# A change to a kernel

A Trainium2 kernel in raw Bass. Each change is traced through the code before it is run; then its result is given, and at the end why.

## The inputs

The reference program's inputs, by name, type and shape:

~~~text
x: float32 [8, 512, 256]
ctx_1024: float32 [8, 1601, 256]
L0_xattn_Wq: float32 [256, 256]
L0_xattn_bq: float32 [256]
L0_xattn_Wk: float32 [256, 256]
L0_xattn_bk: float32 [256]
L0_xattn_Wv: float32 [256, 256]
L0_xattn_bv: float32 [256]
L0_xattn_Wo: float32 [256, 256]
L0_xattn_bo: float32 [256]
L0_ffn_wq: float32 [256, 256]
L0_ffn_wk: float32 [256, 256]
L0_ffn_wv: float32 [256, 256]
L0_ffn_wo: float32 [256, 256]
L0_ffn_w_router: float32 [256, 8]
L0_ffn_wg: float32 [8, 256, 704]
L0_ffn_wu: float32 [8, 256, 704]
L0_ffn_wd: float32 [8, 704, 256]
L0_ffn_g1: float32 [256]
L0_ffn_g2: float32 [256]
~~~

## The kernel

This version passes the check below. Parts that the changes do not touch are left out, as marked.

~~~python
import concourse.bass as bass
from concourse import mybir
from contextlib import ExitStack
F32 = mybir.dt.float32
BF16 = mybir.dt.bfloat16
I32 = mybir.dt.int32
U32 = mybir.dt.uint32
ALU = mybir.AluOpType
ACT = mybir.ActivationFunctionType
AX = mybir.AxisListType
P = 128
DIM = 256
KC = DIM // P
HEADS = 16
HD = DIM // HEADS
GH = 4
GROUPS = HEADS // GH
GR = GH * HD
SEQ = 512
QT = SEQ // P
CTX = 1601
# ... lines 22 to 25 left out
HHALF = HIDDEN // 2
SCALE = HD ** -0.5
# ... lines 28 to 33 left out
SROWS = PAIRS * HD
MROWS = SROWS + 3
VW = 32
# ... lines 37 to 39 left out
    def sb(self, name, shape, dt=F32):
        return self.stack.enter_context(self.nc.sbuf_tensor(self.stage + name, shape, dt))
    def ps(self, name, shape, dt=F32):
        return self.stack.enter_context(self.nc.psum_tensor(self.stage + name, shape, dt))
    def sem(self, name):
        self.sems.append(self.stack.enter_context(self.nc.semaphore(self.stage + name)))
        return self.sems[-1]
# ... lines 47 to 50 left out
def prepare_weights(nc, w, keep):
    with ExitStack() as stack:
# ... lines 53 to 61 left out
        with nc.Block() as block:
# ... lines 63 to 68 left out
            def _(act):
# ... lines 70 to 72 left out
                for n in ("bv", "bo", "g2"):
# ... lines 74 to 80 left out
                for src, dst in (("wq", "wq_rot"), ("wk", "wk_rot")):
                    s = keep[src][:, :, :].rearrange("p c (h t d) -> p (c h) t d", t=2, d=HD // 2)
                    d = keep[dst][:, :, :].rearrange("p c (h t d) -> p (c h) t d", t=2, d=HD // 2)
                    nc.scalar.mul(d[:, :, 0, :], s[:, :, 1, :], -1.0)
                    last = nc.scalar.copy(d[:, :, 1, :], s[:, :, 0, :])
# ... lines 86 to 123 left out
class Norms:
# ... lines 125 to 135 left out
    def sums(self, nc, dve, rows, stats, mv):
        for t in range(QT):
            nc.vector.bn_stats(stats[:, t, :], rows[:, t, :])
        dve.drain()
# ... lines 140 to 142 left out
    def moments(self, nc, dve, rows):
        return self.sums(nc, dve, rows, self.stats, self.mv)
    def mean_square(self, nc, dve, rows):
        self.sums(nc, dve, rows, self.stats2, self.mv2)
        dve.drain()
        nc.vector.tensor_tensor(self.square[:, :], self.mv2[:, :, 0], self.mv2[:, :, 0], ALU.mult)
        dve.drain()
        return nc.vector.tensor_tensor(self.ms[:, :], self.square[:, :], self.mv2[:, :, 1], ALU.add)
def with_next(eng, batches, N, body, ahead=1):
    def at(b, c):
        return (b + c // N, c % N)
    with eng.Fori(0, batches - 1) as b:
        for c in range(N):
            body((b, c), at(b, c + ahead))
    for c in range(N):
        body((batches - 1, c), (batches - 1, c + ahead) if c + ahead < N else None)
def project_inputs(nc, ctx_in, x_in, k_parts, v_rows, q_parts, keep, batches):
    chunks = [(o, min(SEQ, CTX - o)) for o in range(0, CTX, SEQ)]
    CHUNKS = len(chunks)
    ITEMS = CHUNKS + 1
    N = 2 * ITEMS
    assert CHUNKS % 2 == 0 and batches % 2 == 0
    class Step:
        def __init__(self, at):
# ... lines 167 to 169 left out
            self.item = self.c % ITEMS
            self.tokens = self.item == CHUNKS
            self.row = self.pair * 2 + self.c // ITEMS
            self.start, self.size = (0, SEQ) if self.tokens else chunks[self.item]
            self.chunk = self.row * CHUNKS + self.item
        def tiles(self):
            return [(t, min(P, self.size - t * P)) for t in range(-(-self.size // P))]
    def steps(eng, body, ahead=1):
        with_next(eng, batches // 2, N, lambda now, later: body(Step(now), later and Step(later)), ahead)
    with ExitStack() as stack:
        p = Prog(nc, stack, "in_")
        rows = [p.sb(f"rows{i}", [P, QT, DIM]) for i in range(ITEMS)]
        normed = p.sb("x_normed", [P, QT, DIM])
        norm = Norms(p)
        xT = [p.sb(f"rowsT{i}", [P, KC, SEQ]) for i in range(2)]
# ... lines 185 to 191 stand in the diff
        rows_in = [p.sem(f"rows_in{i}") for i in range(ITEMS)]
        sent = [p.sem(f"sent{i}") for i in range(ITEMS)]
        v_sent = [p.sem(f"v_sent{i}") for i in range(2)]
# ... lines 195 to 200 left out
        v_done = p.sem("v_done")
        high_ready = p.sem("high_ready")
        v_ready = p.sem("v_ready")
# ... lines 204 to 210 stand in the diff
        with nc.Block() as block:
            @block.sync
            def _(sp):
                for s in v_sent:
# ... lines 215 to 217 left out
                def load(st):
                    source, length = (x_in, SEQ) if st.tokens else (ctx_in, CTX)
                    src = source[bass.ds(st.row * length + st.start, st.size), :]
                    if st.size >= P:
                        sp.dma_start(rows[st.item][:, 0:st.size // P, :], src.rearrange("(t p) d -> p t d", p=P))\
                          .then_inc(rows_in[st.item], 16)
                    else:
                        sp.dma_start(rows[st.item][0:st.size, 0, :], src).then_inc(rows_in[st.item], 16)
                def step(st, later):
# ... lines 227 to 231 left out
                        load(later)
                    if not st.tokens:
                        sp.wait_ge(v_ready, st.chunk + 2)
# ... lines 235 to 245 stand in the diff
                        sp.dma_start(dst[st.row, a, :, st.start:st.start + st.size]
                                     .rearrange("(c p) n -> p c n", p=P),
                                     parts[st.item][a][:, :, 0:st.size]).then_inc(sent[st.item], 16)
# ... lines 249 to 251 left out
                for s in v_sent:
                    sp.wait_ge(s, VSENT * (batches * (CHUNKS // 2) + 1))
                for s in sent:
                    sp.wait_ge(s, SENT * (batches + 1))
            @block.tensor
            def _(pe):
                pe.sem_inc(k_done, 2)
                def turn(st):
                    if st.tokens:
                        pe.wait_ge(norm_ready, st.row + 1)
                    else:
                        pe.wait_ge(rows_in[st.item], (st.row + 1) * 16)
                    pe.wait_ge(xT_ready, st.n + 1)
                    src = normed if st.tokens else rows[st.item]
                    for t, m in st.tiles():
                        for i in range(KC):
                            last = nc.tensor.transpose(ps_t[st.par][:, i, t * P:t * P + m],
                                                       src[0:m, t, i * P:(i + 1) * P], keep["ident"][0:m, 0:m])
                    last.then_inc(turned, 1)
                def step(st, later):
# ... lines 272 to 276 left out
                    for o in range(KC):
                        for i in range(KC):
                            last = nc.tensor.matmul(ps_k[:, o, 0:st.size], weights[:, i, o * P:(o + 1) * P],
                                                    xT[st.par][:, i, 0:st.size], start=(i == 0), stop=(i == KC - 1))
# ... lines 281 to 283 left out
                    pe.wait_ge(v_ready, st.chunk + 1)
                    for t, m in st.tiles():
                        for i in range(KC):
                            last = nc.tensor.matmul(ps_v[0:m, t, :], xT[st.par][:, i, t * P:t * P + m],
                                                    keep["WvT"][:, i, :], start=(i == 0), stop=(i == KC - 1))
                    last.then_inc(v_done, 1)
                turn(Step((0, 0)))
# ... lines 291 to 302 stand in the diff
                def copy(st):
                    dve.wait_ge(turned, st.n + 1)
                    dve.wait_ge(k_done, st.n + 1)
                    nc.vector.tensor_copy(xT[st.par][:, :, 0:st.size], ps_t[st.par][:, :, 0:st.size])\
                      .then_inc(xT_ready, 1)
                def moments(row):
                    dve.wait_ge(rows_in[CHUNKS], (row + 1) * 16)
                    norm.moments(nc, dve, rows[CHUNKS]).then_inc(mv_ready, 1)
                def normalise(row):
                    dve.wait_ge(std_ready, row + 1)
                    nc.vector.reciprocal(norm.rstd[:, :], norm.std[:, :])
                    dve.drain()
                    for t in range(QT):
                        last = nc.vector.tensor_scalar(normed[:, t, :], rows[CHUNKS][:, t, :], norm.mv[:, t, 0:1],
                                                       norm.rstd[:, t:t + 1], ALU.subtract, ALU.mult)
                    last.then_inc(norm_ready, 1)
                def take_v(st):
# ... lines 320 to 328 stand in the diff
                        copy(later)
                    dve.wait_ge(high_ready, st.n + 2)
                    dve.wait_ge(low_ready, st.n + 1)
                    nc.vector.tensor_tensor(rest[st.par][:, :, 0:st.size], full[st.par][:, :, 0:st.size],
                                            parts[st.item][0][:, :, 0:st.size], ALU.subtract).then_inc(rest_ready, 1)
                    if not st.tokens:
                        take_v(st)
                    if st.item == 0:
                        moments(st.row)
                    if st.item == 1:
                        normalise(st.row)
                copy(Step((0, 0)))
                steps(dve, step)
            @block.scalar
            def _(act):
                act.sem_inc(high_ready, 1)
                def step(st, later):
                    act.wait_ge(k_done, st.n + 3)
                    act.wait_ge(rest_ready, st.n + 1)
                    act.wait_ge(sent[st.item], (st.row + 1) * SENT)
                    bias, scale = (keep["bq"], SCALE) if st.tokens else (keep["bk"], 1.0)
                    for i in range(KC):
                        for dst in (full[st.par], parts[st.item][0]):
                            last = nc.scalar.activation(dst[:, i, 0:st.size], ps_k[:, i, 0:st.size], ACT.Identity,
                                                        bias=bias[:, i:i + 1], scale=scale)
                    last.then_inc(high_ready, 1)
                    if st.item == 0:
# ... lines 356 to 360 left out
            def _(pool):
                pool.sem_inc(low_ready, 2)
                def step(st, later):
                    mid, low = parts[st.item][1:]
                    pool.wait_ge(rest_ready, st.n + 3)
                    pool.sem_inc(pool_turn, 1)
                    nc.gpsimd.tensor_copy(mid[:, :, 0:st.size], rest[st.par][:, :, 0:st.size]).then_inc(mid_ready, 1)
                    pool.wait_ge(mid_ready, st.n + 1)
                    nc.gpsimd.tensor_tensor(low[:, :, 0:st.size], rest[st.par][:, :, 0:st.size],
                                            mid[:, :, 0:st.size], ALU.subtract).then_inc(low_ready, 1)
                steps(pool, step)
        p.clear()
def attention(nc, q_parts, k_parts, v_rows, out_rows, kv, causal, keep, units, beside=None):
    tiles = [(t, min(P, kv - t * P)) for t in range(-(-kv // P))]
    NT = len(tiles)
    STEPS = NT * GH
    RING = 8
    LAG = 5
    BUFS = 4
    VBUFS = 4 if causal else 2
    if causal:
        pieces = [(j, q, [(0, (q + 1) * P)]) for j in range(GH) for q in range(QT)]
        PIECES = 1
    else:
        span = -(-kv // 4)
        starts = [min(i * (kv // 4), kv - span) for i in range(4)]
        pieces = [(j, q, [(s, span) for s in starts[h * 2:h * 2 + 2]])
                  for j in range(GH) for q in range(QT) for h in range(2)]
# ... lines 389 to 395 left out
    assert EARLY > KT and (units - 4) % 4 == 0
    with ExitStack() as stack:
# ... lines 398 to 404 stand in the diff
        nm_rest = p.sb("neg_max_rest", [P, GH * QT])
        nm_parts = p.sb("neg_max_parts", [P, P // (GH * QT), GH * QT], BF16)
        nm_rows = p.sb("neg_max_rows", [3 * GH * QT, P], BF16)
# ... lines 408 to 411 left out
        ones_set = p.sem("ones_set")
        kq_in = [p.sem(f"kq_in{i}") for i in range(BUFS)]
        v_in = [p.sem(f"v_in{i}") for i in range(VBUFS)]
# ... lines 415 to 423 left out
        m_read = p.sem("m_read")
        pool_turn = p.sem("pool_turn")
# ... lines 426 to 432 stand in the diff
            return next(d for d in range(1, 6) if bank_of_step[(s - d) % STEPS] == bank_of_step[s])
        class Unit:
            def __init__(self, i, r):
                self.i, self.r = i, r
                self.n = i * 4 + r
# ... lines 438 to 444 stand in the diff
            def next(self, d):
                return Unit(self.i, self.r + d)
# ... lines 447 to 470 left out
        with nc.Block() as block:
            @block.sync
            def _(sp):
                def load_kq(v):
                    for r in range(PAIRS):
                        sp.dma_start(kp[v.buf][r * HD:(r + 1) * HD, :, :],
                                     k_parts[v.batch, K_PARTS[r], v.rows, :].rearrange("(j d) n -> d j n", d=HD))\
                          .then_inc(kq_in[v.buf], 16)
                        sp.dma_start(qp[v.buf][r * HD:(r + 1) * HD, :, :],
# ... lines 480 to 492 stand in the diff
                def unit(u, after, before=True):
                    if after >= VBUFS - 1:
                        if before:
                            sp.wait_ge(pv_done, u.n * STEPS + RING)
                        load_v(u.next(VBUFS - 1))
# ... lines 498 to 507 left out
                for r in range(VBUFS - 1):
# ... lines 509 to 519 left out
            def _(pe):
                pe.sem_inc(st_done, RING)
                pe.sem_inc(pv_done, RING)
                def maxima(what, v, k):
                    if what in ("piece", "piece0"):
                        j, q, spans = pieces[k]
                        bank = bank_of(v, k) if what == "piece" else k % 2
                        if k == 0:
                            pe.wait_ge(kq_in[v.buf], v.loads(BUFS) * KQ)
# ... lines 529 to 545 left out
                def scores(u, s):
                    t, j = s // GH, s % GH
                    rows = tiles[t][1]
                    q0 = t * P if causal else 0
                    pe.wait_ge(exp_done, u.n * STEPS + s - bank_age(s) + 4)
                    mm = nc.tensor.matmul(ps_st[bank_of_step[s]][0:rows, q0:SEQ], kp[u.buf][0:MROWS, j, t * P:t * P + rows],
                                          qp[u.buf][0:MROWS, j, q0:SEQ], start=True, stop=not causal)
                    if causal:
                        mm = nc.tensor.matmul(ps_st[bank_of_step[s]][0:rows, q0:q0 + P], keep["ident_b"][:, :],
                                              keep["mask_kv_b"][:, :], start=False, stop=True)
                    mm.then_inc(st_done, 1)
                def products(u, t):
                    rows = tiles[t][1]
                    q0 = t * P if causal else 0
                    if t == 0:
                        pe.wait_ge(v_in[u.vbuf], u.loads(VBUFS) * VLOADS)
                        pe.wait_ge(o_read, u.n + 1)
# ... lines 563 to 569 stand in the diff
                    todo = in_order(u, after)
                    pe.wait_ge(m_rows_in, (u.n + 1) * 16 + 1)
                    for s in range(STEPS):
# ... lines 573 to 575 left out
                        if s % GH == GH - 1:
                            if s >= GH:
                                products(u, s // GH - 1)
                            elif before:
                                products(u.next(-1), NT - 1)
                        while todo and (todo[0][0] < s + 1 or s == STEPS - 1):
# ... lines 582 to 588 stand in the diff
                        unit(Unit(i, r), 3)
                for r in range(1, 4):
                    unit(Unit(units // 4 - 1, r), 3 - r)
                products(Unit(units // 4 - 1, 3), NT - 1)
# ... lines 593 to 619 left out
                for r in range(1, 4):
                    unit(Unit(units // 4 - 1, r), 3 - r)
            @block.gpsimd
            def _(pool):
# ... lines 624 to 631 stand in the diff
                    def link(ins):
                        done[0] += 1
                        ins.then_inc(m_step, 1)
# ... lines 635 to 656 left out
            def _(act):
# ... lines 658 to 661 left out
                def exponential(u, s):
                    t = s // GH
                    rows = tiles[t][1]
# ... lines 665 to 667 left out
                    nc.scalar.activation(pr[0:rows, (u.odd * STEPS + s) % RING, q0:SEQ],
                                         ps_st[bank_of_step[s]][0:rows, q0:SEQ], ACT.Exp).then_inc(exp_done, 1)
                def copy_max(v, last):
                    act.wait_ge(s_done, (v.n + 1) * SLOTS + (0 if last else KT))
                    act.wait_ge(m_rows_in, v.n * 16 + 1)
                    nc.scalar.copy(nm_rows[:, :], ps_s[bank_of_max(v, last)][0:3 * GH * QT, 0, 0:P // 2]
# ... lines 674 to 678 left out
                def take_out(u):
                    act.wait_ge(pv_done, (u.n + 1) * STEPS + RING)
                    act.wait_ge(o_sent[u.odd], u.loads(2) * 16)
                    nc.scalar.copy(ob[u.odd][:, :], ps_o[:, :]).then_inc(o_read, 1)
# ... lines 683 to 702 left out
def invert_denominators(nc, out_rows, inverse, own, units):
    n = units * GH
    with ExitStack() as stack:
# ... lines 706 to 711 left out
        with nc.Block() as block:
            @block.sync
            def _(sp):
                src = out_rows.rearrange("u (j w) n -> u j w n", w=VW)[:, :, HD, :].rearrange("u j n -> (u j) n")
                sp.dma_start(den[:, :], src).then_inc(den_in, 16)
# ... lines 717 to 724 left out
def load_attention_out(eng, out_rows, inverse, oT, inv, b, arrived):
    for c in range(KC):
        for u in range(GROUPS // KC):
            src = out_rows[b * GROUPS + (c * (GROUPS // KC) + u), :, :].rearrange("(j w) n -> j w n", w=VW)
            eng.dma_start(oT[u * GR:(u + 1) * GR, c, :], src[:, 0:HD, :]).then_inc(arrived, 16)
        heads = HEADS // KC
        src = inverse[bass.ds(b * HEADS + c * heads, heads), :].unsqueeze(1).broadcast_to([heads, HD, SEQ])
        eng.dma_start(inv[:, c, :], src).then_inc(arrived, 16)
ATT_LOADS = 16 * (GROUPS + KC)
def project_self(nc, x_in, out_rows, inverse, x1_rows, h0_rows, q_parts, k_parts, v_rows, keep, batches):
    with ExitStack() as stack:
# ... lines 736 to 738 left out
        on = p.sb("o_normed", [P, KC, SEQ])
# ... lines 740 to 745 left out
        xT = p.sb("xT", [P, KC, SEQ])
        t1 = [p.sb(f"rope_cos{w}", [P, KC, SEQ]) for w in range(2)]
        t2 = [p.sb(f"rope_sin{w}", [P, KC, SEQ]) for w in range(2)]
# ... lines 749 to 755 stand in the diff
        ps_b = p.ps("ps_b", [P, KC, SEQ])
        att_in = p.sem("att_in")
        x_came = p.sem("x_came")
# ... lines 759 to 777 left out
        low_ready = [p.sem(f"low_ready{w}") for w in range(2)]
        sent = [p.sem(f"sent{w}") for w in range(2)]
        v_done = p.sem("v_done")
# ... lines 781 to 787 stand in the diff
            def _(sp):
                def load(b):
                    sp.wait_ge(on_ready, b + 1)
# ... lines 791 to 794 left out
                def store_rows(b):
                    sp.wait_ge(h0_ready, b + 1)
                    for src, dst in ((x1, x1_rows), (h0, h0_rows)):
                        sp.dma_start(dst[bass.ds(b * SEQ, SEQ), :].rearrange("(t p) d -> p t d", p=P), src[:, :, :])\
# ... lines 799 to 806 left out
                def store_k(b):
                    store_parts(1, b)
# ... lines 809 to 815 stand in the diff
                sp.sem_inc(rows_sent, 32)
                turns(sp, batches, ((0, load), (4, store_k), (3, store_v), (2, store_rows), (3, store_q)))
                for i in range(2):
                    sp.wait_ge(sent[i], SENT * (batches + 1))
                sp.wait_ge(v_sent, 16 * (batches + 1))
                sp.wait_ge(rows_sent, 32 * (batches + 1))
            @block.tensor
            def _(pe):
# ... lines 824 to 830 left out
                def turn_rows(b):
                    pe.wait_ge(xr_ready, b + 2)
                    pe.wait_ge(v_ready, b + 1)
                    for t in range(QT):
                        for i in range(KC):
                            last = nc.tensor.transpose(ps_t[:, i, t * P:(t + 1) * P], xr[:, t, i * P:(i + 1) * P],
# ... lines 837 to 851 left out
                def v_product(b):
                    for t in range(QT):
                        for i in range(KC):
                            last = nc.tensor.matmul(ps_t[:, t // 2, t % 2 * DIM:(t % 2 + 1) * DIM],
                                                    xT[:, i, t * P:(t + 1) * P],
                                                    keep["wv"][:, i, :], start=(i == 0), stop=(i == KC - 1))
                    last.then_inc(v_done, 1)
                turns(pe, batches, ((1, turn_rows), (0, out_product), (1, q_products), (1, v_product),
# ... lines 860 to 868 stand in the diff
                    dve.wait_ge(att_in, (b + 1) * ATT_LOADS)
                    nc.vector.tensor_tensor(on[:, :, :], oT[:, :, :], inv[:, :, :], ALU.mult).then_inc(on_ready, 1)
                def residual(b):
# ... lines 872 to 874 left out
                    nc.vector.tensor_tensor(x1[:, :, :], ps_o[:, :, :], xb[:, :, :], ALU.add).then_inc(x1_ready, 1)
                    dve.drain()
                    norm.moments(nc, dve, x1).then_inc(mv_ready, 1)
                def layer_norm(b):
                    dve.wait_ge(std_ready, b + 1)
                    nc.vector.reciprocal(norm.rstd[:, :], norm.std[:, :])
                    dve.drain()
# ... lines 882 to 886 left out
                    dve.drain()
# ... lines 888 to 904 left out
                turns(dve, batches, ((3, lambda b: subtract_high(1, b)), (1, residual), (0, divide),
# ... lines 906 to 908 left out
            def _(act):
                act.sem_inc(xr_ready, 1)
                act.sem_inc(v_ready, 1)
# ... lines 912 to 924 left out
                def take_turned(b):
                    act.wait_ge(turned, b + 1)
                    for i in range(KC):
                        last = nc.scalar.activation(xT[:, i, :], ps_t[:, i, :], ACT.Copy, scale=keep["g1"][:, i:i + 1])
                    last.then_inc(xT_ready, 1)
# ... lines 930 to 940 stand in the diff
                    nc.scalar.copy(parts[w][0][:, :, :], full[w][:, :, :]).then_inc(hi_ready[w], 1)
# ... lines 942 to 948 stand in the diff
            @block.gpsimd
            def _(pool):
                for s in (*full_ready, *low_ready, xb_ready):
                    pool.sem_inc(s, 1)
                def add_bias(b):
                    pool.wait_ge(x_came, (b + 1) * 16)
                    pool.wait_ge(x1_ready, b + 1)
                    for t in range(QT):
                        last = nc.gpsimd.tensor_tensor(xb[:, t, :], x[:, t, :], keep["bo"][:, :], ALU.add)
                    last.then_inc(xb_ready, 1)
                def add_and_split(w, b):
                    pool.wait_ge(rope_read, b * 2 + w + 2)
                    pool.wait_ge(rest_ready[w], b + 1)
                    nc.gpsimd.tensor_tensor(full[w][:, :, :], t1[w][:, :, :], t2[w][:, :, :], ALU.add)\
# ... lines 963 to 966 left out
                turns(pool, batches, ((3, lambda b: add_and_split(1, b)), (0, add_bias),
                                      (2, lambda b: add_and_split(0, b))))
        p.clear()
def finish_self(nc, out_rows, inverse, x1_rows, h0_rows, y_rows, hn_rows, keep, batches):
    logits = keep["logits"]
    with ExitStack() as stack:
# ... lines 973 to 975 left out
        on = p.sb("o_normed", [P, KC, SEQ])
# ... lines 977 to 985 left out
        ps_t = p.ps("ps_t", [P, KC, SEQ])
# ... lines 987 to 1004 left out
        with nc.Block() as block:
            @block.sync
            def _(sp):
# ... lines 1008 to 1010 left out
                def load_rows(b):
                    sp.wait_ge(y_ready, b + 1)
                    for src, dst in ((x1_rows, x1), (h0_rows, h0)):
                        sp.dma_start(dst[:, :, :], src[bass.ds(b * SEQ, SEQ), :].rearrange("(t p) d -> p t d", p=P))\
                          .then_inc(rows_in, 16)
                turns(sp, batches, ((1, load_rows), (0, load_attention)))
            @block.tensor
            def _(pe):
# ... lines 1019 to 1026 left out
                def turn_rows(b):
                    pe.wait_ge(hn_ready, b + 2)
                    for t in range(QT):
                        for i in range(KC):
                            last = nc.tensor.transpose(ps_t[:, i, t * P:(t + 1) * P], hn[:, t, i * P:(i + 1) * P],
# ... lines 1032 to 1041 left out
                turns(pe, batches, ((2, turn_rows), (0, out_product), (2, router)))
            @block.vector
            def _(dve):
# ... lines 1045 to 1049 left out
                def residual(b):
# ... lines 1051 to 1054 left out
                    nc.vector.tensor_tensor(h[:, :, :], ps_o[:, :, :], h0[:, :, :], ALU.add).then_inc(h_ready, 1)
# ... lines 1056 to 1064 left out
                turns(dve, batches, ((1, residual), (0, divide), (1, mean_square), (1, rms_inverse),
                                     (3, take_logits)))
            @block.scalar
            def _(act):
# ... lines 1069 to 1079 left out
                def take_turned(b):
                    act.wait_ge(turned, b + 2)
                    nc.scalar.copy(hT[:, :, :], ps_t[:, :, :]).then_inc(hT_ready, 1)
# ... lines 1083 to 1092 left out
                turns(act, batches, ((2, take_turned), (0, root_mean_square), (0, scale_rows), (0, store_y),
                                     (1, store_normed)))
                act.wait_ge(y_sent, 16 * (batches + 1))
                act.wait_ge(hn_sent, 16 * (batches + 1))
            @block.gpsimd
            def _(pool):
                pool.sem_inc(y_ready, 1)
                pool.sem_inc(hn_ready, 1)
                def add(b):
                    pool.wait_ge(h_ready, b + 1)
                    pool.wait_ge(y_sent, (b + 1) * 16)
                    nc.gpsimd.tensor_tensor(y[:, :, :], x1[:, :, :], h[:, :, :], ALU.add).then_inc(y_ready, 1)
# ... lines 1105 to 1111 left out
                turns(pool, batches, ((0, add), (0, weigh)))
        p.clear()
def route(nc, keep, tokens):
# ... lines 1115 to 1118 left out
    with ExitStack() as stack:
# ... lines 1120 to 1149 left out
        with nc.Block() as block:
            @block.vector
            def _(dve):
                def tt(out, a, b, op):
                    nc.vector.tensor_tensor(out, a, b, op)
                    dve.drain()
                def reduce(out, a, op):
                    nc.vector.tensor_reduce(out, a, AX.X, op)
                    dve.drain()
# ... lines 1159 to 1163 left out
                reduce(row[:, :], probs[:, :, :], ALU.add)
                nc.vector.reciprocal(left[:, :], row[:, :])
                dve.drain()
                tt(probs[:, :, :], probs[:, :, :], over_e(left[:, :]), ALU.mult)
                for k, pick in enumerate((first, second)):
# ... lines 1169 to 1173 left out
                    if k == 0:
                        nc.vector.scalar_tensor_tensor(out=probs[:, :, :], in0=pick[:, :, :], scalar=-2.0,
                                                       in1=probs[:, :, :], op0=ALU.mult, op1=ALU.add)
                        dve.drain()
                nc.vector.tensor_tensor(chosen[:, :, :], first[:, :, :], second[:, :, :], ALU.add)\
                  .then_inc(chosen_ready, 1)
                tt(row[:, :], top[0][:, :], top[1][:, :], ALU.add)
                nc.vector.reciprocal(left[:, :], row[:, :])
                dve.drain()
# ... lines 1183 to 1186 left out
                dve.drain()
                src, step = 0, 1
                while step < T:
                    a, b = run[src], run[1 - src]
                    nc.vector.tensor_copy(b[:, 0:step, :], a[:, 0:step, :])
                    tt(b[:, step:T, :], a[:, step:T, :], a[:, 0:T - step, :], ALU.add)
                    src, step = 1 - src, step * 2
                total = run[src]
# ... lines 1195 to 1197 left out
                reduce(used[:, :], compare[:, :, 0:n], ALU.add)
                tt(pairs[:, :, :], used[:, :].unsqueeze(1).broadcast_to([P, E, E]),
                   keep["lt8"][:, :].rearrange("p (a b) -> p a b", b=E), ALU.mult)
                reduce(begin[:, :], pairs[:, :, :], ALU.add)
                tt(end[:, :], begin[:, :], used[:, :], ALU.add)
                tt(tile_cmp[:, 0:TILES, :], over_e(keep["iota_tile"][:, 0:TILES], TILES),
                   end[:, :].unsqueeze(1).broadcast_to([P, TILES, E]), ALU.is_ge)
                reduce(tile_f[:, 0:TILES], tile_cmp[:, 0:TILES, :], ALU.add)
                nc.vector.tensor_scalar(expert[:, 0:TILES], tile_f[:, 0:TILES], E - 1.0, None, ALU.min)
                tt(place[:, :, :], total[:, :, :], ps_total[:, :, :], ALU.subtract)
                tt(place[:, :, :], place[:, :, :], ps_rank[:, :, :], ALU.add)
                nc.vector.scalar_tensor_tensor(out=place[:, :, :], in0=begin[:, :].unsqueeze(1).broadcast_to([P, T, E]),
                                               scalar=float(P), in1=place[:, :, :], op0=ALU.mult, op1=ALU.add)
                dve.drain()
# ... lines 1212 to 1229 left out
def scatter_rows(nc, hn_rows, in_sorted, wd, keep, tokens):
    T = tokens // P
    slots = keep["slots"]
    D = 4
    CH = -(-HHALF // P)
    with ExitStack() as stack:
        p = Prog(nc, stack, "scat_")
        rows = [[p.sb(f"token_rows{g}{k}", [P, DIM]) for k in range(D)] for g in range(2)]
# ... lines 1238 to 1244 left out
        with nc.Block() as block:
# ... lines 1246 to 1255 left out
            def _(act):
                full, rest = HHALF // P, HHALF % P
                with act.Fori(0, EXPERTS) as e:
                    for half in range(2):
                        src = wd[bass.ds(e, 1), half * HHALF:(half + 1) * HHALF, :].rearrange("e r n -> (e r) n")
                        at = (e * 2 + half) * (CH * DIM)
                        act.dma_start(keep["wd_sb"][:, bass.ds(at, full * DIM)].rearrange("p (c n) -> p c n", n=DIM),
                                      src[0:full * P, :].rearrange("(c p) n -> p c n", p=P)).then_inc(wd_in, 16)
                        act.dma_start(keep["wd_sb"][0:rest, bass.ds(at + full * DIM, DIM)],
                                      src[full * P:HHALF, :]).then_inc(wd_in, 16)
# ... lines 1266 to 1273 left out
            def _(pool):
# ... lines 1275 to 1277 left out
                def scatter(i, g):
# ... lines 1279 to 1281 left out
                    for k in range(D):
                        for c in range(2):
                            pool.indirect_dma_start(
                                out=in_sorted,
                                out_offset=bass.IndirectOffsetOnAxis(ap=index[g][:, c, k:k + 1], axis=0),
                                in_=rows[g][k][:, :], in_offset=None).then_inc(gone[g], 16)
# ... lines 1288 to 1297 left out
def experts(nc, in_sorted, out_sorted, keep, tiles):
# ... lines 1299 to 1301 left out
    with ExitStack() as stack:
        p = Prog(nc, stack, "moe_")
        rows = [p.sb(f"rows{i}", [P, DIM]) for i in range(2)]
# ... lines 1305 to 1342 left out
        with nc.Block() as block:
            @block.sync
            def _(sp):
# ... lines 1346 to 1348 left out
                def load(t):
                    sp.wait_ge(turned, t.n + 1)
                    sp.dma_start(rows[t.par][:, :], in_sorted[bass.ds(t.n * P, P), :]).then_inc(rows_in[t.par], 16)
# ... lines 1352 to 1365 left out
            def _(pe):
# ... lines 1367 to 1373 left out
                def turn_rows(t):
                    pe.wait_ge(rows_in[t.par], (t.turn + 1) * 16)
                    pe.wait_ge(xT_ready, t.n + 1)
                    for i in range(KC):
                        last = nc.tensor.transpose(ps_x[:, i, :], rows[t.par][:, i * P:(i + 1) * P],
# ... lines 1379 to 1429 left out
            def _(act):
                act.sem_inc(xT_ready, 1)
                act.sem_inc(y_ready, 1)
                def turned_rows(t):
                    act.wait_ge(turned, t.n + 3)
                    nc.scalar.copy(xT[t.par][:, :, :], ps_x[:, :, :]).then_inc(xT_ready, 1)
# ... lines 1436 to 1439 left out
                def result(t):
                    act.wait_ge(down_done, t.n + 2)
                    act.wait_ge(sent[t.par], (t.turn + 1) * 16)
                    nc.scalar.copy(y[t.par][:, :], ps_y[:, :]).then_inc(y_ready, 1)
# ... lines 1444 to 1481 left out
def combine(nc, out_sorted, y_rows, out, keep, tokens):
    T = tokens // P
    slots, weights = keep["slots"], keep["pair_weights"]
    D = 4
    with ExitStack() as stack:
# ... lines 1487 to 1498 left out
        with nc.Block() as block:
# ... lines 1500 to 1533 left out
            def _(dve):
# ... lines 1535 to 1538 left out
                def add(i, g):
                    dve.wait_ge(y_in[g], (i + 1) * 16)
                    for k in range(D):
                        dve.wait_ge(got[g][k], (i + 1) * 32)
                        nc.vector.scalar_tensor_tensor(out=y[g][:, k, :], in0=r[g][k][0][:, :],
                                                       scalar=wt[g][:, 0, k:k + 1], in1=y[g][:, k, :],
                                                       op0=ALU.mult, op1=ALU.add).then_inc(half_summed, 1)
                        dve.wait_ge(half_summed, (i * 2 + g) * D + k + 1)
                        last = nc.vector.scalar_tensor_tensor(out=y[g][:, k, :], in0=r[g][k][1][:, :],
                                                              scalar=wt[g][:, 1, k:k + 1], in1=y[g][:, k, :],
                                                              op0=ALU.mult, op1=ALU.add)
# ... lines 1550 to 1553 left out
                with dve.Fori(0, T // (2 * D) - 1) as i:
                    for g in range(2):
                        add(i, g)
                        prepare(i + 1, g)
                for g in range(2):
                    add(T // (2 * D) - 1, g)
# ... lines 1560 to 1563 left out
def shape_constants():
# ... lines 1565 to 1568 left out
    inv_freq = 1.0 / 10000.0 ** (np.arange(0, HD, 2, dtype=np.float32) / HD)
    angle = np.einsum("i,j->ij", t, inv_freq.astype(np.float32)).astype(np.float32)
    cos = np.tile(np.cos(angle).T, (P // (HD // 2), 1)).astype(np.float32)
    sin = np.tile(np.sin(angle).T, (P // (HD // 2), 1)).astype(np.float32)
# ... lines 1573 to 1615 left out
KEEP_SHAPES = {"WqT": 0, "WkT": 0, "WvT": 0, "WoT": 0, "wq": 0, "wk": 0, "wv": 0, "wo": 0, "wq_rot": 0, "wk_rot": 0}
def build(nc, a, out, batches=8):
    units = batches * GROUPS
# ... lines 1619 to 1630 stand in the diff
    x1_rows = dram("x1_rows", [tokens, DIM])
    h0_rows = dram("h0_rows", [tokens, DIM])
    y_rows = dram("y_rows", [tokens, DIM])
    hn_rows = dram("hn_rows", [tokens, DIM])
    tiles = 2 * tokens // P + EXPERTS
    in_sorted = dram("in_sorted", [tiles * P, DIM])
    out_sorted = dram("out_sorted", [(tiles - 1) * P, DIM])
    with ExitStack() as stack:
        p = Prog(nc, stack, "top_")
        keep = {n: p.sb(f"keep_{n}", [P, KC, DIM]) for n in KEEP_SHAPES}
# ... lines 1641 to 1645 left out
        for n, w in (("bq", KC), ("bk", KC), ("g1", KC), ("bv", DIM), ("bo", DIM), ("g2", DIM), ("ln_eps", 1),
# ... lines 1647 to 1652 left out
        project_inputs(nc, a["ctx"], a["x"], k_parts, v_rows, q_parts, keep, batches)
        with ExitStack() as zeros_stack:
            z, beside = zeros_beside(nc, in_sorted, zeros_stack, tiles, units)
            attention(nc, q_parts, k_parts, v_rows, out_rows, CTX, False, keep, units, beside)
            z.clear()
        invert_denominators(nc, out_rows, inverse, False, units)
        project_self(nc, a["x"], out_rows, inverse, x1_rows, h0_rows, q2_parts, k2_parts, v2_rows, keep, batches)
        beside = gate_up_beside(nc, a, keep, p, units)
        attention(nc, q2_parts, k2_parts, v2_rows, out2_rows, SEQ, True, keep, units, beside)
# ... lines 1662 to 1666 left out
        finish_self(nc, out2_rows, inverse2, x1_rows, h0_rows, y_rows, hn_rows, keep, batches)
# ... lines 1668 to 1673 left out
WEIGHTS = {n: f"L0_xattn_{n}" for n in ("Wq", "bq", "Wk", "bk", "Wv", "bv", "Wo", "bo")}
# ... lines 1675 to 1681 left out
    data = {"x": x.reshape(-1, DIM), "ctx": _np.ascontiguousarray(inputs["ctx_1024"]).reshape(-1, DIM)}
# ... lines 1683 to 1693 left out
~~~

## The check

Each version is built for the chip and then run in the instruction-level simulator with its race detector on. The run must end, and the outputs must be finite and agree with the reference within bounds. A version can fail by a data race, a semaphore race, a deadlock, NaN or inf, wrong values, a read of memory that it has not written, or a refusal by the build. The simulator fills memory that was never written with NaN and refuses most reads of bytes that still belong to an earlier tile.

## Change 1, to the kernel above

~~~diff
--- before.py
+++ after.py
@@ -185,7 +185,7 @@
         full = [p.sb(f"full{i}", [P, KC, SEQ]) for i in range(2)]
         rest = [p.sb(f"rest{i}", [P, KC, SEQ]) for i in range(2)]
         parts = [[p.sb(f"part{i}{a}", [P, KC, SEQ], BF16) for a in range(3)] for i in range(ITEMS)]
-        vpad = [p.sb(f"v_pad{i}", [P, QT, HEADS, VW]) for i in range(2)]
+        vb = [p.sb(f"v_biased{i}", [P, QT, DIM]) for i in range(2)]
         ps_t = [p.ps(f"ps_t{i}", [P, KC, SEQ]) for i in range(2)]
         ps_k = p.ps("ps_k", [P, KC, SEQ])
         ps_v = p.ps("ps_v", [P, QT, DIM])
@@ -204,7 +204,6 @@
         rest_ready = p.sem("rest_ready")
         mid_ready = p.sem("mid_ready")
         low_ready = p.sem("low_ready")
-        pads = p.sem("pads")
         pool_turn = p.sem("pool_turn")
         SENT = 16 * 3
         VSENT = 16
@@ -235,11 +234,9 @@
                         dst = v_rows[st.row, st.start:st.start + st.size, :]
                         if st.size >= P:
                             sp.dma_start(dst.rearrange("(t p) v -> p t v", p=P),
-                                         vpad[st.item % 2][:, 0:st.size // P, :, :]
-                                         .rearrange("p t h v -> p t (h v)")).then_inc(v_sent[st.item % 2], 16)
+                                         vb[st.item % 2][:, 0:st.size // P, :]).then_inc(v_sent[st.item % 2], 16)
                         else:
-                            sp.dma_start(dst, vpad[st.item % 2][0:st.size, 0, :, :]
-                                         .rearrange("p h v -> p (h v)")).then_inc(v_sent[st.item % 2], 16)
+                            sp.dma_start(dst, vb[st.item % 2][0:st.size, 0, :]).then_inc(v_sent[st.item % 2], 16)
                     sp.wait_ge(low_ready, st.n + 3)
                     dst = q_parts if st.tokens else k_parts
                     for a in range(3):
@@ -291,12 +288,6 @@
                 steps(pe, step)
             @block.vector
             def _(dve):
-                for i in range(2):
-                    nc.vector.memset(vpad[i][:, :, :, HD:VW], 0.0).then_inc(pads, 1)
-                dve.wait_ge(pads, 2)
-                for i in range(2):
-                    nc.vector.memset(vpad[i][:, :, :, HD:HD + 1], 1.0).then_inc(pads, 1)
-                dve.wait_ge(pads, 4)
                 dve.sem_inc(xT_ready, 2)
                 dve.sem_inc(v_ready, 1)
                 dve.sem_inc(rest_ready, 2)
@@ -320,9 +311,8 @@
                     dve.wait_ge(v_done, st.chunk + 1)
                     dve.wait_ge(v_sent[st.item % 2], (st.row * (CHUNKS // 2) + st.item // 2 + 1) * VSENT)
                     for t, m in st.tiles():
-                        last = nc.vector.tensor_tensor(vpad[st.item % 2][0:m, t, :, 0:HD],
-                                                       ps_v[0:m, t, :].rearrange("p (h d) -> p h d", d=HD),
-                                                       keep["bv"][0:m, :].rearrange("p (h d) -> p h d", d=HD), ALU.add)
+                        last = nc.vector.tensor_tensor(vb[st.item % 2][0:m, t, :], ps_v[0:m, t, :], keep["bv"][0:m, :],
+                                                       ALU.add)
                     last.then_inc(v_ready, 1)
                 def step(st, later):
                     if later:
@@ -398,7 +388,7 @@
         p = Prog(nc, stack, "att_self_" if causal else "att_cross_")
         kp = [p.sb(f"k_pack{i}", [P, GH, kv], BF16) for i in range(BUFS)]
         qp = [p.sb(f"q_pack{i}", [P, GH, SEQ], BF16) for i in range(BUFS)]
-        va = [p.sb(f"v_tiles{i}", [P, NT, GH * VW]) for i in range(VBUFS)]
+        va = [p.sb(f"v_tiles{i}", [P, NT, GH, VW]) for i in range(VBUFS)]
         pr = p.sb("probs", [P, RING, SEQ])
         nmax = [p.sb(f"neg_max{i}", [P, GH * QT, PIECES]) for i in range(2)]
         nm = p.sb("neg_max_merged", [P, GH * QT])
@@ -426,7 +416,7 @@
         o_read = p.sem("o_read")
         o_sent = [p.sem(f"o_sent{i}") for i in range(2)]
         KQ = 16 * 2 * PAIRS
-        VLOADS = 16 * ((1 if kv >= P else 0) + (1 if kv % P else 0))
+        VLOADS = 16 * GH * ((1 if kv >= P else 0) + (1 if kv % P else 0))
         bank_of_step = [s % 3 for s in range(STEPS - 1)] + [1]
         assert STEPS % 3 == 1
         def bank_age(s):
@@ -438,7 +428,7 @@
                 self.batch = i + r // GROUPS
                 g = r % GROUPS
                 self.rows = slice(g * GR, (g + 1) * GR)
-                self.columns = slice(g * GH * VW, (g + 1) * GH * VW)
+                self.columns = slice(g * GR, (g + 1) * GR)
                 self.odd = r % 2
                 self.buf = r % BUFS
                 self.vbuf = r % VBUFS
@@ -480,13 +470,15 @@
                                      q_parts[v.batch, Q_PARTS[r], v.rows, :].rearrange("(j d) n -> d j n", d=HD))\
                           .then_inc(kq_in[v.buf], 16)
                 def load_v(v):
-                    if kv >= P:
-                        sp.dma_start(va[v.vbuf][:, 0:kv // P, :],
-                                     v_rows[v.batch, 0:kv // P * P, v.columns].rearrange("(t p) v -> p t v", p=P))\
-                          .then_inc(v_in[v.vbuf], 16)
-                    if kv % P:
-                        sp.dma_start(va[v.vbuf][0:kv % P, kv // P, :], v_rows[v.batch, kv // P * P:kv, v.columns])\
-                          .then_inc(v_in[v.vbuf], 16)
+                    for j in range(GH):
+                        src = v_rows[v.batch, :, v.columns.start + j * HD:v.columns.start + (j + 1) * HD]
+                        if kv >= P:
+                            sp.dma_start(va[v.vbuf][:, 0:kv // P, j, 0:HD],
+                                         src[0:kv // P * P, :].rearrange("(t p) v -> p t v", p=P))\
+                              .then_inc(v_in[v.vbuf], 16)
+                        if kv % P:
+                            sp.dma_start(va[v.vbuf][0:kv % P, kv // P, j, 0:HD], src[kv // P * P:kv, :])\
+                              .then_inc(v_in[v.vbuf], 16)
                 def send_out(v):
                     sp.wait_ge(o_read, v.n + 2)
                     sp.dma_start(out_rows[v.n, :, :], ob[v.odd][:, :]).then_inc(o_sent[v.odd], 16)
@@ -563,7 +555,7 @@
                     pe.wait_ge(exp_done, u.n * STEPS + t * GH + GH - 1 + 4)
                     for j in range(GH):
                         nc.tensor.matmul(ps_o[j * VW:(j + 1) * VW, q0:SEQ],
-                                         va[u.vbuf][0:rows, t, j * VW:(j + 1) * VW],
+                                         va[u.vbuf][0:rows, t, j, :],
                                          pr[0:rows, (u.odd * STEPS + t * GH + j) % RING, q0:SEQ],
                                          start=(t == 0), stop=(t == NT - 1)).then_inc(pv_done, 1)
                 def unit(u, after, before=True):
@@ -582,7 +574,7 @@
                             maxima(*todo.pop(0)[1:])
                 for event in before_all():
                     maxima(*event[1:])
-                pe.wait_ge(ones_set, BUFS + 1)
+                pe.wait_ge(ones_set, BUFS + 2 * VBUFS + 1)
                 unit(Unit(0, 0), units - 1, False)
                 with pe.Fori(0, units // 4 - 1) as i:
                     for r in range(1, 5):
@@ -624,8 +616,12 @@
                 for k in range(BUFS):
                     nc.gpsimd.memset(kp[k][SROWS:MROWS, :, :], 1.0).then_inc(ones_set, 1)
                 pool.wait_ge(ones_set, BUFS)
+                for k in range(VBUFS):
+                    nc.gpsimd.memset(va[k][:, :, :, HD + 1:VW], 0.0).then_inc(ones_set, 1)
+                    nc.gpsimd.memset(va[k][:, :, :, HD:HD + 1], 1.0).then_inc(ones_set, 1)
+                pool.wait_ge(ones_set, BUFS + 2 * VBUFS)
                 nc.gpsimd.memset(nm_parts[:, 3:, :], 0.0).then_inc(ones_set, 1)
-                pool.wait_ge(ones_set, BUFS + 1)
+                pool.wait_ge(ones_set, BUFS + 2 * VBUFS + 1)
                 LINKS = 3
                 def split(v):
                     done = [0]
@@ -749,7 +745,7 @@
         full = [p.sb(f"roped{w}", [P, KC, SEQ]) for w in range(2)]
         rest = [p.sb(f"roped_rest{w}", [P, KC, SEQ]) for w in range(2)]
         parts = [[p.sb(f"roped_part{w}{a}", [P, KC, SEQ], BF16) for a in range(3)] for w in range(2)]
-        vpad = p.sb("v_pad", [P, QT, HEADS, VW])
+        vs = p.sb("v_rows", [P, QT, DIM])
         ps_o = p.ps("ps_o", [P, QT, DIM])
         ps_t = p.ps("ps_t", [P, KC, SEQ])
         ps_a = p.ps("ps_a", [P, KC, SEQ])
@@ -781,7 +777,6 @@
         v_ready = p.sem("v_ready")
         rows_sent = p.sem("rows_sent")
         v_sent = p.sem("v_sent")
-        pads = p.sem("pads")
         SENT = 16 * 3
         with nc.Block() as block:
             @block.sync
@@ -809,7 +804,7 @@
                 def store_v(b):
                     sp.wait_ge(v_ready, b + 2)
                     sp.dma_start(v_rows[b, :, :].rearrange("(t p) v -> p t v", p=P),
-                                 vpad[:, :, :, :].rearrange("p t h v -> p t (h v)")).then_inc(v_sent, 16)
+                                 vs[:, :, :]).then_inc(v_sent, 16)
                 for i in range(2):
                     sp.sem_inc(sent[i], SENT)
                 sp.sem_inc(v_sent, 16)
@@ -860,9 +855,6 @@
                                     (1, k_products)))
             @block.vector
             def _(dve):
-                nc.vector.memset(vpad[:, :, :, HD:VW], 0.0)
-                dve.drain()
-                nc.vector.memset(vpad[:, :, :, HD:HD + 1], 1.0).then_inc(pads, 1)
                 for s in (on_ready, x1_ready, rope_read, *rest_ready):
                     dve.sem_inc(s, 1)
                 def divide(b):
@@ -930,11 +922,8 @@
                 def take_v(b):
                     act.wait_ge(v_done, b + 1)
                     act.wait_ge(v_sent, (b + 1) * 16)
-                    for t in range(QT):
-                        last = nc.scalar.copy(vpad[:, t, :, 0:HD],
-                                              ps_t[:, t // 2, t % 2 * DIM:(t % 2 + 1) * DIM]
-                                              .rearrange("p (h d) -> p h d", d=HD))
-                    last.then_inc(v_ready, 1)
+                    nc.scalar.copy(vs[:, :, :].rearrange("p (c t) d -> p c (t d)", c=KC), ps_t[:, :, :])\
+                      .then_inc(v_ready, 1)
                 def high(w, b):
                     act.wait_ge(full_ready[w], b + 2)
                     act.wait_ge(sent[w], (b + 1) * SENT)
@@ -942,7 +931,6 @@
                 def middle(w, b):
                     act.wait_ge(rest_ready[w], b + 2)
                     nc.scalar.copy(parts[w][1][:, :, :], rest[w][:, :, :]).then_inc(mid_ready[w], 1)
-                act.wait_ge(pads, 1)
                 turns(act, batches, ((1, take_turned), (2, lambda b: high(1, b)), (0, deviation),
                                      (2, lambda b: middle(1, b)), (1, take_v), (1, lambda b: high(0, b)),
                                      (0, root_mean_square), (0, scale_rows), (1, lambda b: middle(0, b))))
@@ -1619,12 +1607,12 @@
     dram = lambda name, shape, dt=F32: nc.dram_tensor(name, shape, dt, kind="Internal").ap()
     k_parts = dram("k_parts", [batches, 3, DIM, CTX], BF16)
     q_parts = dram("q_parts", [batches, 3, DIM, SEQ], BF16)
-    v_rows = dram("v_rows", [batches, CTX, HEADS * VW])
+    v_rows = dram("v_rows", [batches, CTX, DIM])
     out_rows = dram("out_rows", [units, P, SEQ])
     inverse = dram("inverse", [units * GH, SEQ])
     k2_parts = dram("k2_parts", [batches, 3, DIM, SEQ], BF16)
     q2_parts = dram("q2_parts", [batches, 3, DIM, SEQ], BF16)
-    v2_rows = dram("v2_rows", [batches, SEQ, HEADS * VW])
+    v2_rows = dram("v2_rows", [batches, SEQ, DIM])
     out2_rows = dram("out2_rows", [units, P, SEQ])
     inverse2 = dram("inverse2", [units * GH, SEQ])
     tokens = batches * SEQ
~~~

### Trace

1. Hunks in order.
- project_inputs: `vpad` [P,QT,HEADS,VW] becomes `vb` [P,QT,DIM]; semaphore `pads` removed.
- SP stores `vb` to `v_rows`, still one DMA per step on `v_sent`.
- DVE pad memsets and two `pads` waits removed; `take_v` writes `vb[0:m, t, :]`.
- attention: `va` becomes [P,NT,GH,VW]; `VLOADS` multiplied by GH; `columns` steps by GR.
- `load_v` issues one or two DMAs per head into `va[..., j, 0:HD]` on `v_in`.
- `products` reads `va[0:rows, t, j, :]`; PE's `ones_set` wait raised.
- Pool adds two memsets per `va` buffer and new `ones_set` waits.
- project_self: `vpad` becomes `vs`; `pads` removed; `store_v` reads `vs`; DVE memsets removed; `take_v` is one copy; `act.wait_ge(pads, 1)` removed.
- build: `v_rows` and `v2_rows` narrow to DIM columns.

2. Numbers. HD=16, GH=4, GR=64, GROUPS=4, VW=32, QT=4, KC=2. Cross: kv=1601=12·128+65, NT=13, VBUFS=2. Causal: kv=512, NT=4, VBUFS=4. `va` holds NT·128 floats as before; `vb` and `vs` shrink from 8 KiB to 4 KiB per partition.

3. `vb` in project_inputs. Chunk sizes are 512, 512, 512, 65. Does the store read unwritten bytes? For 512, `take_v` writes `vb[0:128, t, :]` for t=0..3 and the store reads `[:, 0:4, :]`. For 65, it writes `[0:65, 0, :]` and the store reads `[0:65, 0, :]`. Both match. All three operands are [m,256] fp32, one of them in PSUM, which VectorE allows. The store waits `v_ready >= st.chunk + 2`: primed 1, chunk 0 raises it to 2. Reuse waits `v_sent[item % 2]` at 16 for row 0 item 0 and 32 for item 2, one DMA of 16 per step with VSENT=16.

4. Waits lost in project_inputs. `dve.wait_ge(pads, 2)` and `(pads, 4)` ordered the memsets against each other and against the store that read pad columns. No pad columns remain in `vb`, and the primings `dve.sem_inc(xT_ready, 2)` and the rest now come first without depending on them.

5. `load_v` indices. Group g, head j reads columns g·64+j·16 to +16: g=0,j=0 gives 0:16; g=3,j=3 gives 240:256, inside DIM. Head h sat at `(h d)` columns h·16 in `ps_v`, and h=4g+j agrees with `self.rows`. Cross: destination `[:, 0:12, j, 0:16]` is [128,12,16]; source rows 0:1536 rearranged is [128,12,16]. Tail: `[0:65, 12, j, 0:16]` against `src[1536:1601]`, [65,16]. The SBUF side takes partitions from dim 0 only, and the last dim is a contiguous 64-byte run.

6. Descriptor count. The Trainium skill, "DMA: Bandwidth & Descriptors", limits one SP-issued DMA to 65,535 descriptors per engine. The large load has 128·12=1536 runs and the tail has 65, far under it.

7. `v_in` count. Cross: 4·2=8 DMAs give 128, and VLOADS=16·4·2=128. Causal: 4 DMAs give 64, VLOADS=16·4·1=64. PE waits `u.loads(VBUFS) * VLOADS`; the body of `loads` is left out. Can a later load's increments meet an earlier wait? In unit u, SP waits `pv_done >= u.n*STEPS + RING` and loads unit n+VBUFS−1, whose buffer is that of unit n−1. With priming RING=8 and NT·GH=STEPS increments per unit, cross n=1 needs 60=8+52: all products of unit 0 are complete, so its `v_in` wait has already passed. Each wait value is therefore a whole-load total: 128, 256, and so on per buffer. The same wait orders the overwrite after PE's reads.

8. Pool memsets against the DMAs. SP's opening `load_v` calls show no wait on `ones_set`, so they can overlap the memsets in time. Do the bytes overlap? Per head slot of 128 bytes, the DMA writes bytes 0:64, the ones memset 64:68, the zero memset 68:128. The three ranges are disjoint, which also explains why no wait stands between the two memsets of one buffer; the old version overlapped at column HD and needed one. No later load touches columns 16:32, so the pads persist across all units.

9. Memset legality. GpSimd on SBUF is allowed. `va[k][:, :, :, 17:32]` starts at partition 0, has three free dims (NT, GH, 15), fp32, offset 68 bytes, a multiple of 4. The ones column has dims (NT, GH, 1) with step 32.

10. `ones_set` counts. Cross: four `kp` memsets reach 4, Pool waits 4; four `va` memsets reach 8, Pool waits 4+2·2=8; `nm_parts` reaches 9, Pool and PE wait 9. Causal: 4, then 12, then 13, and BUFS+2·VBUFS+1=13. Could different increments meet a wait? Pool's waits at 4, 8 and 9 each equal the total issued so far, and later memsets are issued only after the wait. PE's wait is the final total. Any further waiter on `ones_set` would lie in lines left out; the printed ones all fit these counts.

11. PE ahead of the later wait. `before_all()` maxima run before `pe.wait_ge(ones_set, ...)`; the printed part waits on `kq_in` and the rest is left out. The first read of `va` is in `products`, called from `unit`, after the wait at 9 or 13. Pool's added memsets wait on nothing from PE, so no cycle forms.

12. `products` reads. Stationary operand `va[0:rows, t, j, :]` is [rows,32], the same bytes as the old slice j·32:(j+1)·32. For t=12, rows=65: columns 0:16 come from the tail DMA on partitions 0:65, columns 16:32 from memsets on all partitions. Partitions 65:128 of tile 12 are never read. Column 16 is 1.0, so `ps_o` row j·32+16 is the denominator that `invert_denominators` picks with `[:, :, HD, :]`; rows 17:32 are zeros, finite.

13. project_self copy. `v_product` writes tile t at `ps_t[:, t // 2, t % 2 * 256 : ...]`: t=0 at (0, 0:256), t=1 at (0, 256:512), t=3 at (1, 256:512). The view `p (c t) d -> p c (t d)` with c=2 places `vs[:, 2c+t, d]` at (c, t·256+d), so tile 3 is (1, 256:512). The shapes are [128,2,512] on both sides. The read spans two banks; the Trainium skill, "Advanced Engine Details and Errata", says trn2 permits that in one instruction. `act.wait_ge(v_done, b + 1)` precedes it, and PE's next write of `ps_t` in `turn_rows` waits `v_ready >= b + 1` on the copy's own increment.

14. `vs` ordering. `store_v` waits `v_ready >= b + 2` (primed 1, batch 0 gives 2); the next copy waits `v_sent >= (b + 1) * 16` (primed 16; batch 1 needs 32). The copy fills all of `vs`. The removed `act.wait_ge(pads, 1)` guarded only the pad columns and the first write to `vpad`; ACT's steps carry their own waits such as `turned` and `v_done`.

15. Weighing. No count disagrees, no read precedes its write, and no index leaves its tensor. The riskiest new access is Pool's unordered memsets into `va` beside SP's first loads; the slices `HD + 1:VW`, `HD:HD + 1` and `0:HD` keep them on separate bytes, and `pe.wait_ge(ones_set, BUFS + 2 * VBUFS + 1)` orders the reader. The residual risk is a race report on these interleaved ranges. The forecast is a pass.

Verdict before the run: it passes the check (chance of passing: 80 in 100).

### Result

The version passed the check. It also gave the right result on a Trainium2 chip.

## Why change 1 passed

A near version failed with a data race:

~~~text
RaceCondition: Serialization hazard (Pool instruction with Q7 core 0 writing SBUF partitions 96-111 then Pool instruction with Q7 core 6 writing SBUF partitions 96-111): the earlier instruction is Pool instruction #91 and engine Pool is only synchronized with Pool instructions through #87 when the current instruction issues; two Q7 cores both reading, or both writing, the same 16 SBUF partitions at the same time can corrupt data and hang the Pool engine (seen on trn2 hardware). Make the Pool engine wait for the earlier instruction's completion before it issues the current one.
Earlier instruction:
[cut]
~~~

From that version to this one:

~~~diff
--- before.py
+++ after.py
@@ -616,4 +616,5 @@
                 for k in range(BUFS):
                     nc.gpsimd.memset(kp[k][SROWS:MROWS, :, :], 1.0).then_inc(ones_set, 1)
+                pool.wait_ge(ones_set, BUFS)
                 for k in range(VBUFS):
                     nc.gpsimd.memset(va[k][:, :, :, HD + 1:VW], 0.0).then_inc(ones_set, 1)
~~~

The weakest place was Pool's own queue. The added memsets into `va[k]` cover all 128 partitions and follow the memsets into `kp[k][SROWS:MROWS, :, :]`, which cover three partitions. `pool.wait_ge(ones_set, BUFS)`, kept from the kernel before the change, holds Pool until all four `kp` memsets have completed.

The near version lacks only that line. Its message names core 0 and then core 6 writing partitions 96-111. The pair is likely the last `kp` memset (#91, four past #87, with BUFS = 4) and the first `va` memset. That reading implies SROWS = 96; `PAIRS` is not printed.

The deciding rule comes from the message: two Q7 cores must not both write the same 16 partitions at once. Different tensors do not lift it. The memsets into `va` need no wait among themselves, likely because they share one partition range, so each core keeps its partitions.

The Trainium skill, "GPSIMD Engine Reference", agrees that consecutive Pool instructions are no barrier between cores. The near version on the chip: not run.

The trace in hindsight. Steps 7, 10 and 13 carried the forecast, and their numbers recount: 128, 64 and 60; 4, 8, 9 and 4, 12, 13.

The trace missed the risk the near version shows. Step 10 counted `pool.wait_ge(ones_set, BUFS)` without seeing that it separates the `kp` memsets from the `va` memsets across Q7 cores. Step 8's "disjoint" bytes are not enough between Pool instructions; the shared partition range is likely what clears the `va` pair.

The pass settles step 15's doubt: no race was reported on the interleaved ranges. Steps 3, 7, 10 and 11 rested on left-out lines: the `v_sent` priming, `loads`, other `ones_set` waiters and the rest of `maxima`.

To carry over. When a GpSimd write is added next to another GpSimd write, compare their partition ranges as well as their bytes. If the ranges overlap but start at different partitions, check that Pool waits for the earlier one's completion or drains in between, even when the tensors differ.
